# Reordering of the edge phase's first two groups and of its tail across the scalar, vector and tensor engines

A Trainium2 kernel in raw Bass, reviewed for correctness before it was run.

## The reference

~~~python
import numpy as np
import jax
import jax.numpy as jnp
def _softmax(x, axis=-1):
    return jax.nn.softmax(x, axis=axis)
def _gelu(x):
    return jax.nn.gelu(x, approximate=True)
def _silu(x):
    return jax.nn.silu(x)
def _sigmoid(x):
    return jax.nn.sigmoid(x)
def _layernorm(x, axis=-1, eps=1e-05):
    m = jnp.mean(x, axis=axis, keepdims=True)
    v = jnp.var(x, axis=axis, keepdims=True)
    return (x - m) / jnp.sqrt(v + eps)
def _scatter_add(tgt, idx, src, axis=0):
    return tgt.at[idx].add(src)
def _segment_sum(src, seg, n):
    return jax.ops.segment_sum(src, seg, n)
kernel_name = 'mk_gnn_ffn_d1_gnn_r64_a5ac6f'
def setup_inputs(seed: int=0):
    np.random.seed(seed)
    _w = jnp.asarray
    def _rec_inputs():
        import jax
        import jax.numpy as jnp
        _gk = jax.random.key(seed)
        x = -8.776e-05 + 1 * jax.random.normal(jax.random.fold_in(_gk, 1), (10000, 512), jnp.float32)
        src = jax.random.randint(jax.random.fold_in(_gk, 2), (2500,), 0, 10000, jnp.int32)
        dst = jax.random.randint(jax.random.fold_in(_gk, 3), (2500,), 0, 10000, jnp.int32)
        _o = jnp.argsort(dst, stable=True)
        src = src[_o]
        dst = dst[_o]
        edge_attr_128 = 0.000283511 + 1.00007 * jax.random.normal(jax.random.fold_in(_gk, 11), (2500, 128), jnp.float32)
        return (x, src, dst, edge_attr_128)
    x, src, dst, edge_attr_128 = _rec_inputs()
    def _L0_gnn_setup():
        import jax, jax.numpy as jnp
        import numpy as np
        N, E = (10000, 150000)
        HD, ED = (512, 128)
        BN_EPS = 1e-05
        key = jax.random.key(seed)
        ks = jax.random.split(key, 16)
        s = 0.02
        return {'h': jax.random.normal(ks[0], (N, HD), jnp.float32), 'edge_index': jax.random.randint(ks[1], (2, E), 0, N, jnp.int32), 'edge_attr': jax.random.normal(ks[2], (E, ED), jnp.float32), 'W1': jax.random.normal(ks[3], (HD, HD + ED), jnp.float32) * s, 'b1': jnp.zeros((HD,), jnp.float32), 'W2': jax.random.normal(ks[4], (HD, HD), jnp.float32) * s, 'b2': jnp.zeros((HD,), jnp.float32), 'W_ih': jax.random.normal(ks[5], (3 * HD, HD), jnp.float32) * s, 'W_hh': jax.random.normal(ks[6], (3 * HD, HD), jnp.float32) * s, 'b_ih': jnp.zeros((3 * HD,), jnp.float32), 'b_hh': jnp.zeros((3 * HD,), jnp.float32), 'gamma': jnp.ones((HD,), jnp.float32), 'beta': jnp.zeros((HD,), jnp.float32), 'run_mean': jnp.zeros((HD,), jnp.float32), 'run_var': jnp.ones((HD,), jnp.float32)}
    _L0_gnn_all = _L0_gnn_setup()
    _L0_gnn_in = {k: v for k, v in _L0_gnn_all.items() if k in ('W1', 'b1', 'W2', 'b2', 'W_ih', 'W_hh', 'b_ih', 'b_hh', 'gamma', 'beta', 'run_mean', 'run_var')}
    del _L0_gnn_all
    def _L0_ffn_setup():
        import jax, jax.numpy as jnp
        import numpy as np
        S, B, D, F, E, K = (1024, 2, 512, 32, 8, 2)
        key = jax.random.key(seed)
        ks = jax.random.split(key, 12)
        s = lambda *sh: 1.0 / np.sqrt(sh[0])
        inp = {'x': jax.random.normal(ks[0], (S, B, D), dtype=jnp.float32), 'Wg': jax.random.normal(ks[1], (D, E), dtype=jnp.float32) * s(D), 'bg': jnp.zeros((E,), dtype=jnp.float32), 'W1': jax.random.normal(ks[2], (E, D, F), dtype=jnp.float32) * s(D), 'b1': jnp.zeros((E, F), dtype=jnp.float32), 'W2': jax.random.normal(ks[3], (E, F, D), dtype=jnp.float32) * s(F), 'b2': jnp.zeros((E, D), dtype=jnp.float32), 'Ws1': jax.random.normal(ks[4], (D, F), dtype=jnp.float32) * s(D), 'bs1': jnp.zeros((F,), dtype=jnp.float32), 'Ws2': jax.random.normal(ks[5], (F, D), dtype=jnp.float32) * s(F), 'bs2': jnp.zeros((D,), dtype=jnp.float32)}
        return inp
    _L0_ffn_all = _L0_ffn_setup()
    _L0_ffn_in = {k: v for k, v in _L0_ffn_all.items() if k in ('Wg', 'bg', 'W1', 'b1', 'W2', 'b2', 'Ws1', 'bs1', 'Ws2', 'bs2')}
    del _L0_ffn_all
    return {'x': x, 'src': src, 'dst': dst, 'edge_attr_128': edge_attr_128, 'L0_gnn_W1': _L0_gnn_in['W1'], 'L0_gnn_b1': _L0_gnn_in['b1'], 'L0_gnn_W2': _L0_gnn_in['W2'], 'L0_gnn_b2': _L0_gnn_in['b2'], 'L0_gnn_W_ih': _L0_gnn_in['W_ih'], 'L0_gnn_W_hh': _L0_gnn_in['W_hh'], 'L0_gnn_b_ih': _L0_gnn_in['b_ih'], 'L0_gnn_b_hh': _L0_gnn_in['b_hh'], 'L0_gnn_gamma': _L0_gnn_in['gamma'], 'L0_gnn_beta': _L0_gnn_in['beta'], 'L0_gnn_run_mean': _L0_gnn_in['run_mean'], 'L0_gnn_run_var': _L0_gnn_in['run_var'], 'L0_ffn_Wg': _L0_ffn_in['Wg'], 'L0_ffn_bg': _L0_ffn_in['bg'], 'L0_ffn_W1': _L0_ffn_in['W1'], 'L0_ffn_b1': _L0_ffn_in['b1'], 'L0_ffn_W2': _L0_ffn_in['W2'], 'L0_ffn_b2': _L0_ffn_in['b2'], 'L0_ffn_Ws1': _L0_ffn_in['Ws1'], 'L0_ffn_bs1': _L0_ffn_in['bs1'], 'L0_ffn_Ws2': _L0_ffn_in['Ws2'], 'L0_ffn_bs2': _L0_ffn_in['bs2']}
def reference(x, src, dst, edge_attr_128, L0_gnn_W1, L0_gnn_b1, L0_gnn_W2, L0_gnn_b2, L0_gnn_W_ih, L0_gnn_W_hh, L0_gnn_b_ih, L0_gnn_b_hh, L0_gnn_gamma, L0_gnn_beta, L0_gnn_run_mean, L0_gnn_run_var, L0_ffn_Wg, L0_ffn_bg, L0_ffn_W1, L0_ffn_b1, L0_ffn_W2, L0_ffn_b2, L0_ffn_Ws1, L0_ffn_bs1, L0_ffn_Ws2, L0_ffn_bs2):
    import jax
    import jax.numpy as jnp
    def _L0_gnn_ref(h, edge_index, edge_attr, W1, b1, W2, b2, W_ih, W_hh, b_ih, b_hh, gamma, beta, run_mean, run_var):
        import jax, jax.numpy as jnp
        import numpy as np
        N, E = (10000, 150000)
        HD, ED = (512, 128)
        BN_EPS = 1e-05
        src, dst = (edge_index[0], edge_index[1])
        m_in = jnp.concatenate([h[src], edge_attr], axis=1)
        m = jax.nn.relu(m_in @ W1.T + b1) @ W2.T + b2
        agg = jax.ops.segment_sum(m, dst, num_segments=h.shape[0])
        gi = agg @ W_ih.T + b_ih
        gh = h @ W_hh.T + b_hh
        i_r, i_z, i_n = jnp.split(gi, 3, axis=1)
        h_r, h_z, h_n = jnp.split(gh, 3, axis=1)
        r = jax.nn.sigmoid(i_r + h_r)
        z = jax.nn.sigmoid(i_z + h_z)
        n = jnp.tanh(i_n + r * h_n)
        h_new = (1.0 - z) * n + z * h
        bn = gamma * (h_new - run_mean) * jax.lax.rsqrt(run_var + BN_EPS) + beta
        return h + bn
    def _L0_ffn_ref(x, Wg, bg, W1, b1, W2, b2, Ws1, bs1, Ws2, bs2):
        import jax, jax.numpy as jnp
        import numpy as np
        S, B, D, F, E, K = (1024, 2, 512, 32, 8, 2)
        gate_logits = jnp.einsum('sbd,de->sbe', x, Wg) + bg
        weights, selected = jax.lax.top_k(gate_logits, K)
        weights = jax.nn.softmax(weights.astype(jnp.float32), axis=-1)
        onehot = jax.nn.one_hot(selected, E, dtype=weights.dtype)
        comb = jnp.einsum('sbk,sbke->sbe', weights, onehot)
        h = jax.nn.relu(jnp.einsum('sbd,edf->sbef', x, W1) + b1)
        y = jnp.einsum('sbef,efd->sbed', h, W2) + b2
        out = jnp.einsum('sbe,sbed->sbd', comb, y)
        hs = jax.nn.relu(jnp.einsum('sbd,df->sbf', x, Ws1) + bs1)
        shared = jnp.einsum('sbf,fd->sbd', hs, Ws2) + bs2
        out = out + 1.0 / K * shared
        return out
    edge_index = jnp.stack([src, dst])
    x = x + _L0_gnn_ref(_layernorm(x, axis=-1), edge_index, edge_attr_128, L0_gnn_W1, L0_gnn_b1, L0_gnn_W2, L0_gnn_b2, L0_gnn_W_ih, L0_gnn_W_hh, L0_gnn_b_ih, L0_gnn_b_hh, L0_gnn_gamma, L0_gnn_beta, L0_gnn_run_mean, L0_gnn_run_var)
    x = x + _L0_ffn_ref(_layernorm(x, axis=-1)[None], L0_ffn_Wg, L0_ffn_bg, L0_ffn_W1, L0_ffn_b1, L0_ffn_W2, L0_ffn_b2, L0_ffn_Ws1, L0_ffn_bs1, L0_ffn_Ws2, L0_ffn_bs2)[0]
    return x
_drawn_inputs = setup_inputs
def setup_inputs(seed=0):
    import zlib
    import numpy as np
    out = dict(_drawn_inputs(seed))
    spreads = {'L0_gnn_b1': (0.0, 0.8),
     'L0_gnn_b2': (0.0, 0.72),
     'L0_gnn_b_ih': (0.0, 0.1),
     'L0_gnn_b_hh': (0.0, 0.316),
     'L0_gnn_gamma': (1.0, 0.2),
     'L0_gnn_beta': (0.0, 0.1),
     'L0_gnn_run_mean': (0.0, 0.1),
     'L0_gnn_run_var': (1.0, 0.2),
     'L0_ffn_bg': (0.0, 0.1),
     'L0_ffn_b1': (0.0, 0.391),
     'L0_ffn_b2': (0.0, 0.275),
     'L0_ffn_bs1': (0.0, 0.519),
     'L0_ffn_bs2': (0.0, 0.403)}
    factors = {'edge_attr_128': 8.0, 'L0_gnn_W1': 5.372, 'L0_gnn_W2': 4.672, 'L0_gnn_W_ih': 4.075}
    for name, (base, spread) in spreads.items():
        noise = np.random.default_rng([zlib.crc32(name.encode()), seed]).standard_normal(out[name].shape)
        drawn = base * np.exp(spread * noise) if base else spread * noise
        out[name] = jnp.asarray(drawn.astype(out[name].dtype))
    for name, factor in factors.items():
        out[name] = (out[name] * factor).astype(out[name].dtype)
    return out
~~~

## The kernel before

This version passed the check below.

Parts that the change does not touch are left out, as marked.

~~~python
import math
import concourse.bass as bass
from concourse import mybir
F32 = mybir.dt.float32
F32R = mybir.dt.float32r
I32 = mybir.dt.int32
U32 = mybir.dt.uint32
ALU = mybir.AluOpType
ACT = mybir.ActivationFunctionType
AX_X = mybir.AxisListType.X
P = 128
EPS = 1e-5
def gnn_ffn(nc, x, src, dst, dst_rows, dst_back, attr_t, w1t, b1, w2, b2, wih_t, whh_t, whh, x_cols, b_ih, b_hh, gamma, beta,
            run_mean, run_var, f1w, bg, eb1, bs1, f2w, out):
    N, D = x.shape
    R, EC = src.shape
    NT = N // R
    E = R * EC
    DK = D // P
    K1 = w1t.shape[0] // P
    G3 = 3 * D
    NE, HE, HS = bg.shape[0], eb1.shape[0], bs1.shape[0]
    HF = HE // NE
    F1 = NE + HE + HS
    KF = 3
    V = HS + NE + 1
    SUP = 4
    NSUP = EC // SUP
    SW = SUP * R
    SUB = 2
    NSUB = (EC - SUP) // SUB
    HW = SUB * R
    GE = (EC + 7) // 8
    assert N == R * NT and EC == SUP * NSUP and HE == (KF - 1) * P and 3 * V <= P
    gates_in = nc.dram_tensor("gates_in", (E + R, G3), F32, kind="Internal").ap()
    bn_rows = nc.dram_tensor("bn_rows", (2, D), F32, kind="Internal").ap()
    mean_row = nc.dram_tensor("mean_row", (1, G3), F32, kind="Internal").ap()
    slot_of_node = nc.dram_tensor("slot_of_node", (N + E, 1), I32, kind="Internal").ap()
    ALIGN = 256
    GS = 2
# ... lines 41 to 79 left out
    bank = [nc.alloc_psum_tensor(f"bank{k}", [P, 512], F32) for k in range(8)]
    def sem(name):
        return nc.alloc_semaphore(name)
# ... lines 83 to 246 left out
    FW = KF - 1
# ... lines 248 to 253 left out
    FIRST, UNROLL = 4, 4
# ... lines 255 to 367 left out
    LOOPS = (NT - 2 - FIRST) // UNROLL
# ... lines 369 to 403 left out
    ROOT = math.sqrt(D)
# ... lines 405 to 440 left out
    HALVES = (slice(0, SUP // 2), slice(SUP // 2, SUP))
# ... lines 442 to 445 left out
    LAST_BANKS = (0, 1, 4, 5, 6, 7)
# ... lines 447 to 464 left out
    with nc.Block() as block:
        @block.sync
        def _(sp):
# ... lines 468 to 470 left out
            def destinations(g):
                sp.wait_ge(same_done, SUP * g)
                sp.dma_start(row_i[:, :], dst_rows[g:g + 1, :].broadcast_to((R, SW))).then_inc(row_in, 16)
            def store(c):
                sp.wait_ge(g_added, 3 * (c + 1))
# ... lines 476 to 487 left out
            sp.dma_start(w2_raw[:, :, :], w2v).then_inc(w2_in, 16)
            sp.dma_start(row_i[:, :], dst_rows[0:1, :].broadcast_to((R, SW))).then_inc(row_in, 16)
            sp.dma_start(b2_col[:, :], b2).then_inc(b2_in, 16)
            for k in range(2):
                sp.dma_start(wih_raw[:, k, :], wihv[:, k, :]).then_inc(wih_in[k], 16)
            sp.dma_start(ig_bias[:, :], bcast(b_ih)).then_inc(bias_in, 16)
            sp.dma_start(ig_bhh[:, :], bcast(b_hh[0:2 * D])).then_inc(bias_in, 16)
            for k in range(2, DK):
                sp.dma_start(wih_raw[:, k, :], wihv[:, k, :]).then_inc(wih_in[k], 16)
            sp.dma_start(all_dst_i[:, :], dst_back.broadcast_to((R, E))).then_inc(all_dst_in, 16)
            attributes(1)
            for n, of in enumerate((gamma, beta, run_mean, run_var)):
# ... lines 500 to 505 left out
            sp.dma_start(bn_rows.rearrange("n (p k) -> p n k", p=P), bn_cols[:, 0:2, :]).then_inc(bn_out, 16)
            sp.wait_ge(bias_done, 1)
            sp.dma_start(gates_in[0:R, :], ig_bias[:, :]).then_inc(bias_stored, 16)
            for g in range(1, NSUP - 1):
                if g == 1:
# ... lines 511 to 524 left out
                if g == 2:
# ... lines 526 to 529 left out
                    for n, to in enumerate((bn_scale, bn_shift)):
                        sp.dma_start(to[:, :], bn_rows[n:n + 1, :].broadcast_to((R, D))).then_inc(bn_back, 16)
            sp.wait_ge(rows_summed, G3 // P)
            sp.dma_start(mean_row.rearrange("o (p t) -> p (o t)", p=P), mean_cols[:, :]).then_inc(bn_out, 16)
            for j in range(2):
                store(SUP * (NSUP - 2) + j)
            sp.wait_ge(bn_out, 32)
            sp.dma_start(whh_mean[:, :], mean_row.broadcast_to((P, G3))).then_inc(mean_back, 16)
            sp.wait_ge(l1, EC)
            sp.wait_ge(msg_done, EC)
# ... lines 540 to 554 left out
            sp.wait_ge(agg, EC)
            sp.dma_start(f1_raw[:, :, 0:F1], f1v).then_inc(f1_in, 16)
            sp.dma_start(f2_raw[:, :, :], f2v[:, 0:FW, :]).then_inc(f2_in, 16)
            sp.dma_start(f2_last[:, :], f2v[:, FW, :]).then_inc(f2_in, 16)
# ... lines 559 to 565 left out
        def _(pool):
# ... lines 567 to 572 left out
            def carry(c):
# ... lines 574 to 584 left out
                pool.indirect_dma_start(out=out_of(c), out_offset=None, in_=gates_in[0:R + ahead * R, :],
                                        in_offset=bass.IndirectOffsetOnAxis(ap=carry_at[:, c:c + 1], axis=0),
                                        ).then_inc(carried[s], 16)
            def front(g, of=slice(0, SUP)):
                n = fronts(g) if of.stop == SUP else g + 1
                pool.wait_ge(var_e, n)
# ... lines 591 to 636 left out
            pool.wait_ge(bn_step, 4)
            pool.tensor_tensor(bn_beta, bn_beta, bn_mean, ALU.subtract).then_inc(bn_step, 1)
            entered = 0
            for g in range(1, NSUP):
# ... lines 641 to 663 left out
        def _(act):
            def hi_of(hi, raw):
                return act.activation(hi, raw, ACT.Copy)
            def normalise(g, of=slice(0, SUP)):
                act.wait_ge(nmr_ready, 1 if g == 0 and of.start == 0 else fronts(g))
                for j in range(SUP)[of]:
# ... lines 670 to 675 left out
            def transposed_hi(g, j):
                wait_from(act, l1, DK * g)
                act.wait_ge(t_e, SUP * g + j + 1)
                act.activation(m_hi[:, 0:DK, j * R:(j + 1) * R],
                               bank_of_rows(g, j)[:, 0:DK * R].rearrange("p (k r) -> p k r", k=DK),
                               ACT.Copy).then_inc(t_hi, 1)
            def messages_hi(g, j):
                act.wait_ge(msg_done, SUP * g + j + 1)
                wait_from(act, agg, DK * g)
                act.activation(msg_hi[:, j, :], msg_raw[:, j, :], ACT.Relu).then_inc(msg_hi_done, 1)
            def sums_hi(g, f):
                act.wait_ge(agg, DK * g + f + 1)
                wait_from(act, g_prod, 3 * SUP * g)
                act.activation(a_hi[:, f, :], bank_of_sums(g, f)[:, 0:SW], ACT.Copy).then_inc(a_hi_done, 1)
            def wih_hi_of(k):
                act.wait_ge(wih_in[k], 16)
                if k == DK - 1:
                    act.wait_ge(bias_done, 1)
                hi_of(wih_hi[:, k, :], wih_raw[:, k, :]).then_inc(wih_hi_done, 1)
            def fused_hi(q, i):
                act.wait_ge(fused_prod, 3 + DK * (q + 1))
                act.activation(wih_hi[:, i, q * D:(q + 1) * D], bank_of_fused(q, i)[:, :], ACT.Copy)\
                    .then_inc(fused_hi_done, 1)
            for n, at in enumerate((slice(0, 3), slice(3, K1))):
                act.wait_ge(w1_in[n], 16)
                hi_of(w1_hi[:, at, :], w1_raw[:, at, :]).then_inc(w1_hi_done, 1)
            attributes_hi(0)
            for of in HALVES:
                normalise(0, of)
            for j in range(SUP):
                transposed_hi(0, j)
            act.wait_ge(w2_in, 16)
            hi_of(w2_hi[:, :, :], w2_raw[:, :, :]).then_inc(w2_hi_done, 1)
            act.wait_ge(b2_in, 16)
            hi_of(b2_hi[:, :, :], b2_col[:, :].unsqueeze(2).broadcast_to((P, DK, P))).then_inc(w2_hi_done, 1)
            for j in range(2):
                messages_hi(0, j)
            wih_hi_of(0)
            messages_hi(0, 2)
            for of in HALVES:
                normalise(1, of)
            messages_hi(0, 3)
            for j in range(2):
                transposed_hi(1, j)
            attributes_hi(1)
            for j in range(2, SUP):
                transposed_hi(1, j)
            for f in range(DK):
                sums_hi(0, f)
            wih_hi_of(1)
            for j in range(2):
                messages_hi(1, j)
                wih_hi_of(2 + j)
            for j in range(2, SUP):
                messages_hi(1, j)
            for q in range(3):
                act.wait_ge(fused_prod, q + 1)
                act.activation(v_row[:, q * D:(q + 1) * D], bank_of_v(q)[:, :], ACT.Copy).then_inc(fused_hi_done, 1)
            normalise(2)
            attributes_hi(2)
            for q in range(3):
                for i in range(DK):
                    fused_hi(q, i)
            for j in range(SUP):
                transposed_hi(2, j)
            for f in range(DK):
                sums_hi(1, f)
            def sums_of_whh(n):
                act.wait_ge(rows_in, 16 * (n + 1))
                for i in range(3):
                    at = 3 * n + i
                    act.activation(whh_rows[:, i, :], whh_rows[:, i, :], ACT.Copy, scale=1.0 / D,
                                   accum_out=mean_cols[:, at:at + 1]).then_inc(rows_summed, 1)
            for g in range(2, NSUP):
                for j in range(2):
# ... lines 751 to 770 left out
            act.wait_ge(f1_in, 16)
            act.activation(f1_hi[:, :, 0:F1], f1_raw[:, :, 0:F1], ACT.Copy).then_inc(f_hi_done, 1)
            first_norm(act, Period(0, -FIRST - 1))
            first_rows(act, Period(0, -FIRST - 1))
            act.wait_ge(f2_in, 32)
            act.activation(f2_hi[:, 0:FW, :], f2_raw[:, :, :], ACT.Copy).then_inc(f_hi_done, 1)
            act.activation(warm[:, :], eps_col[:, :], ACT.Sigmoid)
        @block.vector
        def _(dve):
            def lo_of(lo, raw, hi):
                return dve.tensor_tensor(lo, raw, hi.bitcast(F32), ALU.subtract)
            def stats(g, of=slice(0, SUP)):
                if g > 0:
                    dve.wait_ge(nmr_ready, fronts(g - 1))
# ... lines 785 to 791 left out
                dve.tensor_scalar(nm_e[:, of], mv_e[:, of, 0], -1.0, None, ALU.mult)
                dve.tensor_scalar(ve_e[:, of], mv_e[:, of, 1], EPS, None, ALU.add).then_inc(var_e, 1)
            def wih_lo_of(k):
                dve.wait_ge(wih_hi_done, k + 1)
                lo_of(wih_lo[:, k, :], wih_raw[:, k, :], wih_hi[:, k, :]).then_inc(wih_lo_done, 1)
            def attributes_lo(g):
                dve.wait_ge(attr_hi, g + 1)
                lo_of(m_lo[:, K1 - 1, :], m_raw[:, K1 - 1, :], m_hi[:, K1 - 1, :]).then_inc(attr_lo, 1)
            def transposed_lo(g, j):
                dve.wait_ge(t_hi, SUP * g + j + 1)
                dve.tensor_tensor(m_lo[:, 0:DK, j * R:(j + 1) * R],
                                  bank_of_rows(g, j)[:, 0:DK * R].rearrange("p (k r) -> p k r", k=DK),
                                  m_hi[:, 0:DK, j * R:(j + 1) * R].bitcast(F32), ALU.subtract).then_inc(t_lo, 1)
            def compare(g):
                if g == 0:
                    dve.wait_ge(dst_f_done, 4)
                dve.wait_ge(row_in, 16 * (g + 1))
                wait_from(dve, agg, DK * g)
                for i in range(SUP):
                    of = slice(0, SW) if g == 0 else slice(i // SUB * HW, (i // SUB + 1) * HW)
                    dve.tensor_scalar(same[:, i, 0:of.stop - of.start], row_i[:, of],
                                      dst_f[:, SUP * g + i:SUP * g + i + 1], None, ALU.is_equal).then_inc(same_done, 1)
                dve.wait_ge(same_done, SUP * (g + 1))
                of = SW if g == 0 else HW
                dve.tensor_reduce(deg[:, SUP * g:SUP * (g + 1)], same[:, :, 0:of].bitcast(F32), AX_X, ALU.add)\
                    .then_inc(deg_done, 1)
            def messages(g, j):
                dve.wait_ge(l1, SUP * g + j + 1)
                wait_from(dve, agg, DK * g)
                dve.tensor_tensor(msg_raw[:, j, :], bank[j % 2][0:R, :], b1_row[:, :], ALU.add)\
                    .then_inc(msg_done, 1)
            def messages_lo(g, j):
                dve.wait_ge(msg_hi_done, SUP * g + j + 1)
                dve.scalar_tensor_tensor(msg_lo[:, j, :], msg_raw[:, j, :], 0.0, msg_hi[:, j, :].bitcast(F32),
                                         ALU.max, ALU.subtract).then_inc(msg_lo_done, 1)
            def fused_lo(q):
                for i in range(DK):
                    dve.wait_ge(fused_hi_done, 3 + DK * q + i + 1)
                    at = slice(q * D, (q + 1) * D)
                    dve.tensor_tensor(wih_lo[:, i, at], bank_of_fused(q, i)[:, :], wih_hi[:, i, at].bitcast(F32),
                                      ALU.subtract).then_inc(fused_lo_done, 1)
            def sums_lo(g, of=slice(0, DK)):
                for f in range(DK)[of]:
                    dve.wait_ge(a_hi_done, DK * g + f + 1)
                    dve.tensor_tensor(a_lo[:, f, :], bank_of_sums(g, f)[:, 0:SW], a_hi[:, f, :].bitcast(F32),
                                      ALU.subtract).then_inc(a_lo_done, 1)
            def take_gates(c, q):
                at = slice(q * D, (q + 1) * D)
                if q == 0:
                    dve.wait_ge(deg_done, c // SUP + 1)
                    dve.wait_ge(fused_hi_done, 3)
                dve.wait_ge(g_prod, 3 * c + q + 1)
                dve.scalar_tensor_tensor(bank_of(c, q)[0:R, :], v_row[:, at], deg[:, c:c + 1], bank_of(c, q)[0:R, :],
                                         ALU.mult, ALU.add).then_inc(g_deg, 1)
                before = ig_bias[:, at]
                if c >= SUP:
                    before = out_of(c)[:, at]
                    if q == 0:
                        dve.wait_ge(carried[slot_of(c)], 16 * carries(c))
                elif q == 0 and c >= GS:
                    dve.wait_ge(g_stored[c % GS], 16 * (c // GS))
                dve.wait_ge(g_deg, 3 * c + q + 1)
                dve.tensor_tensor(out_of(c)[:, at], bank_of(c, q)[0:R, :], before, ALU.add).then_inc(g_added, 1)
            def find(q):
                dve.max_index(found[:, 8 * q:8 * q + 8], dst_f[:, 8 * q:8 * q + 8], all_dst[:, 0:E])\
                    .then_inc(found_all, 1)
            def find_before(n):
                dve.max_index(group_found[:, n, :], gval[:, n, :], all_dst[:, E - SW - n * HW:E + EC])\
                    .then_inc(found_all, 1)
            def last_places():
                dve.wait_ge(iotas, 8)
                dve.wait_ge(found_all, GE + NSUB)
                dve.tensor_copy(found_f[:, :], found[:, :]).then_inc(place_step, 1)
                dve.tensor_copy(group_found_f[:, :, :], group_found[:, :, :]).then_inc(group_step, 1)
                eights = dst_f[:, :].rearrange("p (q i) -> p q i", i=8)
                dve.tensor_tensor(paired[:, :, :, :], eights.unsqueeze(3).broadcast_to((R, GE, 8, 8)),
                                  eights.unsqueeze(2).broadcast_to((R, GE, 8, 8)), ALU.is_equal).then_inc(place_step, 1)
                twos = gval[:, :, 0:SUB]
                dve.tensor_tensor(group_paired[:, :, :, :],
# ... lines 871 to 873 left out
                dve.wait_ge(place_step, 2)
                dve.tensor_scalar(found_f[:, :], found_f[:, :], -1.0, float(E), ALU.mult, ALU.add).then_inc(place_step, 1)
                dve.wait_ge(group_step, 2)
                dve.tensor_tensor(group_found_f[:, :, :], group_base[:, :, :], group_found_f[:, :, :],
                                  ALU.subtract).then_inc(group_step, 1)
                dve.wait_ge(place_step, 3)
                dve.tensor_tensor(paired[:, :, :, :], paired[:, :, :, :],
                                  found_f[:, :].rearrange("p (q i) -> p q i", i=8).unsqueeze(2)
                                  .broadcast_to((R, GE, 8, 8)), ALU.mult).then_inc(place_step, 1)
                dve.wait_ge(group_step, 3)
                dve.tensor_tensor(group_paired[:, :, :, :], group_paired[:, :, :, :],
# ... lines 885 to 893 left out
                dve.tensor_tensor(is_last[:, :], last_place[:, 0:EC], own_end[:, :], ALU.is_equal).then_inc(last_done, 1)
                dve.tensor_tensor(to_node[:, :], dst_f[:, 0:EC], spare_node[:, :], ALU.subtract).then_inc(last_done, 1)
                dve.wait_ge(group_step, 5)
                dve.tensor_scalar(has_earlier[:, SUP:EC], group_place[:, SUP:EC], 0.0, None, ALU.is_gt)\
# ... lines 898 to 905 left out
                dve.wait_ge(last_done, 3)
                dve.tensor_tensor(node_at[:, :], to_node[:, :], spare_node[:, :], ALU.add).then_inc(targets, 1)
                dve.wait_ge(group_step, 8)
                dve.tensor_tensor(to_row[:, SUP:EC], to_row[:, SUP:EC], spare_row[:, SUP:EC], ALU.add)\
                    .then_inc(group_step, 1)
                dve.wait_ge(group_step, 9)
                dve.tensor_scalar(carry_at[:, SUP:EC], to_row[:, SUP:EC], float(R - 1), None, ALU.add).then_inc(targets, 1)
            dve.memset(dst_f[:, :], -1.0).then_inc(dst_f_done, 1)
            dve.memset(gval[:, :, :], -1.0).then_inc(dst_f_done, 1)
            def w1_lo_of(n, at):
                dve.wait_ge(w1_hi_done, n + 1)
                lo_of(w1_lo[:, at, :], w1_raw[:, at, :], w1_hi[:, at, :]).then_inc(w1_lo_done, 1)
            w1_lo_of(0, slice(0, 3))
            for of in HALVES:
                stats(0, of)
            w1_lo_of(1, slice(3, K1))
            attributes_lo(0)
            for j in range(SUP):
                transposed_lo(0, j)
            dve.wait_ge(w2_hi_done, 1)
            lo_of(w2_lo[:, :, :], w2_raw[:, :, :], w2_hi[:, :, :]).then_inc(w2_lo_done, 1)
            dve.wait_ge(dst_in, 16)
            dve.wait_ge(dst_f_done, 2)
            dve.tensor_copy(dst_f[:, 0:EC], dst_i[:, :]).then_inc(dst_f_done, 1)
            dve.tensor_copy(gval[:, :, 0:SUB], dst_i[:, SUP:EC].rearrange("p (g j) -> p g j", j=SUB)).then_inc(dst_f_done, 1)
            dve.wait_ge(b2_in, 16)
            dve.wait_ge(w2_hi_done, 2)
            dve.tensor_tensor(b2_lo[:, :, :], b2_col[:, :].unsqueeze(2).broadcast_to((P, DK, P)),
                              b2_hi[:, :, :].bitcast(F32), ALU.subtract).then_inc(w2_lo_done, 1)
            dve.wait_ge(b1_in, 16)
            messages(0, 0)
            stats(1)
            messages(0, 1)
            messages_lo(0, 0)
            compare(0)
            messages(0, 2)
            messages_lo(0, 1)
            messages(0, 3)
            messages_lo(0, 2)
            messages_lo(0, 3)
            for j in range(2):
                transposed_lo(1, j)
            attributes_lo(1)
            for j in range(2, SUP):
                transposed_lo(1, j)
            dve.wait_ge(bias_in, 32)
            dve.tensor_tensor(ig_bias[:, 0:2 * D], ig_bias[:, 0:2 * D], ig_bhh[:, :], ALU.add).then_inc(bias_done, 1)
            sums_lo(0)
            dve.wait_ge(bias_done, 1)
            for k in range(2):
                wih_lo_of(k)
            messages(1, 0)
            compare(1)
            messages(1, 1)
            messages_lo(1, 0)
            wih_lo_of(2)
            messages(1, 2)
            messages_lo(1, 1)
            wih_lo_of(3)
            messages(1, 3)
            messages_lo(1, 2)
            messages_lo(1, 3)
            stats(2)
            dve.wait_ge(bn_in, 64)
            dve.tensor_scalar(bn_cols[:, 3, :], bn_cols[:, 3, :], EPS, None, ALU.add).then_inc(bn_step, 1)
            attributes_lo(2)
            dve.wait_ge(all_dst_in, 16)
            dve.tensor_copy(all_dst[:, 0:E], all_dst_i[:, :]).then_inc(all_dst_done, 1)
            dve.tensor_copy(all_dst[:, E:E + EC], dst_f[:, 0:EC]).then_inc(all_dst_done, 1)
            dve.wait_ge(all_dst_done, 2).then_inc(held["dve"], 1)
            for n in range(GE):
                find(n)
            fused_lo(0)
            for n in range(NSUB // 2):
                find_before(n)
            fused_lo(1)
            for n in range(NSUB // 2, NSUB):
                find_before(n)
            fused_lo(2)
            for q in range(3):
                take_gates(0, q)
            last_places()
            for c in range(1, SUP):
                for j in (2 * c - 2, 2 * c - 1):
                    if j < SUP:
                        transposed_lo(2, j)
                for q in range(3):
                    take_gates(c, q)
            sums_lo(1)
            for g in range(2, NSUP):
                messages(g, 0)
                compare(g)
                messages(g, 1)
                messages_lo(g, 0)
                messages_lo(g, 1)
                if g + 1 < NSUP:
                    stats(g + 1)
                for j in range(2):
                    for q in range(3):
                        take_gates(SUP * (g - 1) + j, q)
                messages(g, 2)
                messages(g, 3)
                messages_lo(g, 2)
                messages_lo(g, 3)
                for j in range(2, SUP):
                    if g + 1 < NSUP:
                        if j == 2:
                            attributes_lo(g + 1)
# ... lines 1014 to 1024 left out
            dve.tensor_scalar(is_lo[:, 1:2], is_lo[:, 0:1], -1.0, None, ALU.mult).then_inc(f2_step, 1)
            dve.wait_ge(f2_step, 5)
            def centre(k):
                dve.wait_ge(whh_in[k], 16)
                dve.tensor_tensor(whh_raw[:, k, :], whh_raw[:, k, :], whh_mean[:, :], ALU.subtract)\
                    .then_inc(whh_centred, 1)
            def whh_lo_of(k):
                dve.wait_ge(whh_hi_done, k + 1)
                lo_of(whh_lo[:, k, :], whh_raw[:, k, :], whh_hi[:, k, :]).then_inc(whh_lo_done, 1)
            last = EC - SUP
            for j in range(2):
                x_low(dve, Period(0, j - FIRST - 1))
            dve.wait_ge(mean_back, 16)
            for k in range(DK - 1):
                centre(k)
            for q in range(3):
                take_gates(last, q)
            whh_lo_of(0)
            for q in range(3):
                take_gates(last + 1, q)
                if q < 2:
                    whh_lo_of(q + 1)
            centre(DK - 1)
            for q in range(3):
                take_gates(last + 2, q)
                if q == 1:
                    whh_lo_of(DK - 1)
            for q in range(3):
                take_gates(last + 3, q)
                if q == 0:
                    dve.wait_ge(f_hi_done, 1)
                    dve.tensor_tensor(f1_lo[:, :, 0:F1], f1_raw[:, :, 0:F1], f1_hi[:, :, 0:F1].bitcast(F32), ALU.subtract)\
                        .then_inc(f_lo_done, 1)
            dve.wait_ge(f2_in, 32)
            dve.tensor_copy(f2_last_hi[:, :], f2_last[:, :]).then_inc(f2_step, 1)
            dve.wait_ge(f_hi_done, 2)
            dve.tensor_tensor(f2_lo[:, :, :], f2_raw[:, :, :], f2_hi[:, 0:FW, :].bitcast(F32), ALU.subtract)\
                .then_inc(f_lo_done, 1)
            dve.wait_ge(f2_step, 6)
            dve.scalar_tensor_tensor(f2_hi[:, FW, :], f2_last_hi[:, :].bitcast(F32), is_lo[:, 1:2], f2_last[:, :],
                                     ALU.mult, ALU.add).then_inc(f_lo_done, 1)
        @block.tensor
        def _(pe):
            def transposes(g, j):
                pe.wait_ge(h_e, SUP * g + j + 1)
                if g > 0:
                    pe.wait_ge(t_lo, SUP * g + j - 1)
                for k in range(DK):
                    last = pe.transpose(bank_of_rows(g, j)[:, k * R:(k + 1) * R], xs[:, j, k * P:(k + 1) * P],
                                        ident[0:R, 0:R])
                last.then_inc(t_e, 1)
            def layer1(g, tiles=range(SUP)):
                for j in tiles:
                    if j == 0:
                        pe.wait_ge(attr_lo, g + 1)
                    pe.wait_ge(t_lo, SUP * g + j + 1)
                    if j < 2:
                        wait_from(pe, a_lo_done, DK * (g - 1) + j + 1)
                    else:
                        pe.wait_ge(msg_done, SUP * g + j - 1)
                    n = 0
                    for k in range(K1):
                        if g == 0 and j == 0 and k in (0, 3):
                            pe.wait_ge(w1_lo_done, 1 + k // 3)
                        for m, w in ((m_hi, w1_hi), (m_hi, w1_lo), (m_lo, w1_hi)):
                            last = pe.matmul(bank[j % 2][0:R, :], m[:, k, j * R:(j + 1) * R], w[:, k, :],
                                             start=n == 0, stop=n == 3 * K1 - 1)
                            n += 1
                    last.then_inc(l1, 1)
            def fused_weights():
                pe.wait_ge(w2_lo_done, 2)
                pe.wait_ge(a_lo_done, DK)
                for q in range(3):
                    n = 0
                    for k in range(DK):
                        if q == 0:
                            pe.wait_ge(wih_lo_done, k + 1)
                        for b, w in ((b2_hi, wih_hi), (b2_hi, wih_lo), (b2_lo, wih_hi)):
                            last = pe.matmul(bank_of_v(q)[:, :], b[:, k, :], w[:, k, q * D:(q + 1) * D],
                                             start=n == 0, stop=n == 3 * DK - 1)
                            n += 1
                    last.then_inc(fused_prod, 1)
                for q in range(3):
                    if q == 0:
# ... lines 1109 to 1111 left out
                    for i in range(DK):
# ... lines 1113 to 1115 left out
                        for k in range(DK):
                            for a, w in ((w2_hi, wih_hi), (w2_hi, wih_lo), (w2_lo, wih_hi)):
                                last = pe.matmul(bank_of_fused(q, i)[:, :], a[:, k, i * P:(i + 1) * P],
                                                 w[:, k, q * D:(q + 1) * D], start=n == 0, stop=n == 3 * DK - 1)
                                n += 1
                        last.then_inc(fused_prod, 1)
            def sums(g):
                pe.wait_ge(same_done, SUP * (g + 1))
                pe.wait_ge(msg_lo_done, SUP * (g + 1))
                tiles = SUP if g == 0 else SUB
                for f in range(DK):
                    if 0 < g < NSUP - 1 and f >= 2:
                        pe.wait_ge(t_lo, SUP * (g + 1) + f + 1)
                    for first in range(0, SUP, tiles):
                        n = 0
                        for i in range(first, first + tiles):
                            for m in (msg_hi, msg_lo):
# ... lines 1133 to 1135 left out
                                n += 1
                    last.then_inc(agg, 1)
            def product(g, j):
                if j == 0 and g < NSUP - 1:
                    pe.wait_ge(a_lo_done, DK * (g + 1))
                c = SUP * g + j
                for q in range(3):
# ... lines 1143 to 1145 left out
                    for k in range(DK):
# ... lines 1147 to 1149 left out
                            pe.wait_ge(a_lo_done, DK * g + k + 1)
                        for a, w in ((a_hi, wih_hi), (a_hi, wih_lo), (a_lo, wih_hi)):
                            last = pe.matmul(to[0:R, :], a[:, k, j * R:(j + 1) * R], w[:, k, q * D:(q + 1) * D],
                                             start=n == 0, stop=n == 3 * DK - 1)
                            n += 1
                    last.then_inc(g_prod, 1)
            def keep_running(n):
                for _ in range(n):
                    pe.transpose(bank[7][:, 0:P], ident[:, :], ident[:, :])
            pe.wait_ge(consts, 2)
            keep_running(14)
            for j in range(SUP):
                transposes(0, j)
            keep_running(8)
            layer1(0)
            for j in range(SUP):
                transposes(1, j)
            sums(0)
            layer1(1)
            fused_weights()
            for j in range(SUP):
                product(0, j)
                if j < 2:
                    transposes(2, 2 * j)
                    transposes(2, 2 * j + 1)
            sums(1)
            for g in range(2, NSUP):
                for j in (0, 2):
                    layer1(g, (j, j + 1))
                    if j == 2 and g + 1 < NSUP:
                        transposes(g + 1, 0)
                        transposes(g + 1, 1)
                    product(g - 1, j)
                    if j == 2 and g + 1 < NSUP:
# ... lines 1184 to 1217 left out
        def _(pool):
# ... lines 1219 to 1239 left out
            def body(p):
# ... lines 1241 to 1260 left out
                if p.has(-2):
                    s = p.slot(-2)
                    pool.wait_ge(extra_hi_done, t - 1)
                    pool.tensor_tensor(hid[:, s, HE + 2 * V:HE + 3 * V], extra[:, :], hid[:, s, HE:HE + V],
                                       ALU.subtract).then_inc(extra_lo_done, 1)
                if p.has(1):
                    s = p.slot(1)
                    pool.wait_ge(x_h_done, t + 2)
                    wait_from(pool, x1_done, t)
                    pool.tensor_tensor(x_h_b[:, s, :], x_h[:, s, :], bn_shift[:, :], ALU.add).then_inc(x_h_b_done, 1)
                if p.has(2) and not p.early(2):
                    pool.wait_ge(gates_loaded[p.slot(0)], 16 * (p.turn(0) + 1))
                    slots(p, 2)
                if p.has(0):
# ... lines 1275 to 1280 left out
                    pool.wait_ge(r_hn_done, t + 1)
                    pool.tensor_tensor(n_pre[:, :], r_hn[:, :], gates[:, s, 2 * D:G3], ALU.add).then_inc(n_pre_done, 1)
                if p.has(0):
                    s = p.slot(0)
                    pool.wait_ge(n_done, t + 1)
                    pool.wait_ge(h_done, t + 1)
                    wait_from(pool, z_h_n_done, t)
                    pool.tensor_tensor(h_n[:, :], h[:, s, :], n_gate[:, s, :], ALU.subtract).then_inc(h_n_done, 1)
                if p.has(2):
                    norm(p, 2, 1)
# ... lines 1291 to 1298 left out
        def _(act):
            def body(p):
# ... lines 1301 to 1307 left out
                if p.has(-2):
# ... lines 1309 to 1311 left out
                    act.activation(hid[:, s, HE:HE + 2 * V].bitcast(F32R).rearrange("p (q v) -> p q v", q=2),
                                   extra[:, :].unsqueeze(1).broadcast_to((R, 2, V)), ACT.Copy).then_inc(extra_hi_done, 1)
                if p.has(-1):
                    s = p.slot(-1)
# ... lines 1316 to 1338 left out
                if p.has(-1):
# ... lines 1340 to 1342 left out
                    wait_from(act, extra_lo_done, t - 1)
                    act.activation(extra[:, 0:HS], f1[:, NE + HE:F1], ACT.Relu, scale=0.5).then_inc(shared_done, 1)
                    act.wait_ge(gap_done, t)
                    wait_from(act, comb2_done, t - 1)
# ... lines 1347 to 1350 left out
        def _(dve):
            def products_of_n(dve, p):
# ... lines 1353 to 1356 left out
                dve.scalar_tensor_tensor(hn[:, s, :], b_n[0:R, :], rstd[1][:, p.slot4(1):p.slot4(1) + 1],
                                         hn_bias[:, :], ALU.mult, ALU.add).then_inc(hn_done, 1)
            def first_products(dve, p):
                dve.wait_ge(iotas, 9)
# ... lines 1361 to 1363 left out
            def body(p):
# ... lines 1365 to 1369 left out
                if p.has(0):
# ... lines 1371 to 1374 left out
                    dve.scalar_tensor_tensor(z_pre[:, :], b_z[0:R, :], rstd[1][:, p.slot4(0):p.slot4(0) + 1],
                                             gates[:, s, D:2 * D], ALU.mult, ALU.add).then_inc(z_pre_done, 1)
                if p.has(-2):
                    dve.wait_ge(hid_hi_done, t - 1)
# ... lines 1379 to 1381 left out
                if p.has(-1):
                    dve.wait_ge(f1_prod, t)
                    dve.tensor_tensor(f1, f1, f1_bias[:, :], ALU.add).then_inc(f1_done, 1)
                    dve.wait_ge(f1_done, t).then_inc(held["dve"], 1)
                    dve.max(top[:, :], f1[:, 0:NE]).then_inc(top_done, 1)
                    dve.wait_ge(top_done, t)
                    wait_from(dve, weight_done, 2 * (t - 1))
                    dve.tensor_scalar(gap[:, :], top[:, 0:1], top[:, 1:2], None, ALU.subtract).then_inc(gap_done, 1)
                    dve.max_index(top_i[:, :], top[:, :], f1[:, 0:NE]).then_inc(top_i_done, 1)
                if p.has(0):
# ... lines 1392 to 1395 left out
                    dve.wait_ge(z_h_n_done, t + 1)
                    dve.tensor_tensor(chain, chain, n_gate[:, s, :], ALU.add).then_inc(h_new_done, 1)
                    dve.wait_ge(h_new_done, t + 1)
                    dve.tensor_tensor(chain, chain, bn_scale[:, :], ALU.mult).then_inc(scaled_done, 1)
                    dve.wait_ge(scaled_done, t + 1)
                    dve.wait_ge(x_h_b_done, t + 1)
                    wait_from(dve, y_done, t - 3)
                    dve.tensor_tensor(x1[:, p.slot4(0), :], chain, x_h_b[:, s, :], ALU.add).then_inc(x1_done, 1)
                    dve.wait_ge(x1_done, t + 1)
                    dve.bn_stats(st[2][:, :], x1[:, p.slot4(0), :]).then_inc(st_done[2], 1)
                    statistics(dve, p, 0, 2)
                    mean_var(dve, p, 0, 2)
                if p.has(-1):
# ... lines 1409 to 1418 left out
                    wait_from(dve, extra_lo_done, t - 1)
                    dve.tensor_tensor(extra[:, HS:HS + NE], comb1, comb2[:, :], ALU.add).then_inc(comb_done, 1)
                    dve.wait_ge(comb_done, t)
                    wait_from(dve, hid_turned, t - 2)
# ... lines 1423 to 1503 left out
def kernel(x, src, dst, edge_attr_128, L0_gnn_W1, L0_gnn_b1, L0_gnn_W2, L0_gnn_b2, L0_gnn_W_ih, L0_gnn_W_hh,
# ... lines 1505 to 1538 left out
    args = [nc.dram_tensor(k, v.shape, mybir.dt.from_np(v.dtype), kind="ExternalInput").ap()
            for k, v in arrays.items()]
    out = nc.dram_tensor("out", tuple(np.asarray(x).shape), F32, kind="ExternalOutput").ap()
# ... lines 1542 to 1545 left out
~~~

## The change

The change tightens the start of the edge phase. Normalisation of group 1, the rounding of `W_ih` and the hi/lo split of group 0's sums are interleaved so that the tensor engine gets its operands sooner, and the transposes of group 1 are split around `sums(0)`. The degree reduction is taken out of `compare` into `count`, so that the one-hot matrices reach the tensor engine earlier and the reduction fills a later gap on the vector engine. At the tail, `take_gates` is split into its bias half and its carried half, so that useful work runs while the carried rows are still arriving.

~~~diff
--- before.py
+++ after.py
@@ -709,25 +709,24 @@
             act.wait_ge(b2_in, 16)
             hi_of(b2_hi[:, :, :], b2_col[:, :].unsqueeze(2).broadcast_to((P, DK, P))).then_inc(w2_hi_done, 1)
             for j in range(2):
                 messages_hi(0, j)
-            wih_hi_of(0)
+            normalise(1, HALVES[0])
             messages_hi(0, 2)
-            for of in HALVES:
-                normalise(1, of)
             messages_hi(0, 3)
             for j in range(2):
                 transposed_hi(1, j)
+            normalise(1, HALVES[1])
             attributes_hi(1)
+            wih_hi_of(0)
+            for f in range(DK):
+                sums_hi(0, f)
+                if f < 2:
+                    wih_hi_of(f + 1)
             for j in range(2, SUP):
                 transposed_hi(1, j)
-            for f in range(DK):
-                sums_hi(0, f)
-            wih_hi_of(1)
-            for j in range(2):
-                messages_hi(1, j)
-                wih_hi_of(2 + j)
-            for j in range(2, SUP):
+            wih_hi_of(3)
+            for j in range(SUP):
                 messages_hi(1, j)
             for q in range(3):
                 act.wait_ge(fused_prod, q + 1)
                 act.activation(v_row[:, q * D:(q + 1) * D], bank_of_v(q)[:, :], ACT.Copy).then_inc(fused_hi_done, 1)
@@ -810,8 +809,9 @@
                 for i in range(SUP):
                     of = slice(0, SW) if g == 0 else slice(i // SUB * HW, (i // SUB + 1) * HW)
                     dve.tensor_scalar(same[:, i, 0:of.stop - of.start], row_i[:, of],
                                       dst_f[:, SUP * g + i:SUP * g + i + 1], None, ALU.is_equal).then_inc(same_done, 1)
+            def count(g):
                 dve.wait_ge(same_done, SUP * (g + 1))
                 of = SW if g == 0 else HW
                 dve.tensor_reduce(deg[:, SUP * g:SUP * (g + 1)], same[:, :, 0:of].bitcast(F32), AX_X, ALU.add)\
                     .then_inc(deg_done, 1)
@@ -834,16 +834,18 @@
                 for f in range(DK)[of]:
                     dve.wait_ge(a_hi_done, DK * g + f + 1)
                     dve.tensor_tensor(a_lo[:, f, :], bank_of_sums(g, f)[:, 0:SW], a_hi[:, f, :].bitcast(F32),
                                       ALU.subtract).then_inc(a_lo_done, 1)
-            def take_gates(c, q):
+            def add_bias_of_edges(c, q):
                 at = slice(q * D, (q + 1) * D)
                 if q == 0:
                     dve.wait_ge(deg_done, c // SUP + 1)
                     dve.wait_ge(fused_hi_done, 3)
                 dve.wait_ge(g_prod, 3 * c + q + 1)
                 dve.scalar_tensor_tensor(bank_of(c, q)[0:R, :], v_row[:, at], deg[:, c:c + 1], bank_of(c, q)[0:R, :],
                                          ALU.mult, ALU.add).then_inc(g_deg, 1)
+            def add_to_carried(c, q):
+                at = slice(q * D, (q + 1) * D)
                 before = ig_bias[:, at]
                 if c >= SUP:
                     before = out_of(c)[:, at]
                     if q == 0:
@@ -851,8 +853,11 @@
                 elif q == 0 and c >= GS:
                     dve.wait_ge(g_stored[c % GS], 16 * (c // GS))
                 dve.wait_ge(g_deg, 3 * c + q + 1)
                 dve.tensor_tensor(out_of(c)[:, at], bank_of(c, q)[0:R, :], before, ALU.add).then_inc(g_added, 1)
+            def take_gates(c, q):
+                add_bias_of_edges(c, q)
+                add_to_carried(c, q)
             def find(q):
                 dve.max_index(found[:, 8 * q:8 * q + 8], dst_f[:, 8 * q:8 * q + 8], all_dst[:, 0:E])\
                     .then_inc(found_all, 1)
             def find_before(n):
@@ -927,45 +932,48 @@
             dve.wait_ge(dst_in, 16)
             dve.wait_ge(dst_f_done, 2)
             dve.tensor_copy(dst_f[:, 0:EC], dst_i[:, :]).then_inc(dst_f_done, 1)
             dve.tensor_copy(gval[:, :, 0:SUB], dst_i[:, SUP:EC].rearrange("p (g j) -> p g j", j=SUB)).then_inc(dst_f_done, 1)
-            dve.wait_ge(b2_in, 16)
-            dve.wait_ge(w2_hi_done, 2)
-            dve.tensor_tensor(b2_lo[:, :, :], b2_col[:, :].unsqueeze(2).broadcast_to((P, DK, P)),
-                              b2_hi[:, :, :].bitcast(F32), ALU.subtract).then_inc(w2_lo_done, 1)
             dve.wait_ge(b1_in, 16)
             messages(0, 0)
-            stats(1)
+            compare(0)
             messages(0, 1)
             messages_lo(0, 0)
-            compare(0)
+            stats(1)
             messages(0, 2)
             messages_lo(0, 1)
             messages(0, 3)
             messages_lo(0, 2)
             messages_lo(0, 3)
             for j in range(2):
                 transposed_lo(1, j)
+            dve.wait_ge(bias_in, 32)
+            dve.tensor_tensor(ig_bias[:, 0:2 * D], ig_bias[:, 0:2 * D], ig_bhh[:, :], ALU.add).then_inc(bias_done, 1)
             attributes_lo(1)
+            wih_lo_of(0)
+            for f in range(DK):
+                sums_lo(0, slice(f, f + 1))
+                if f < 2:
+                    wih_lo_of(f + 1)
             for j in range(2, SUP):
                 transposed_lo(1, j)
-            dve.wait_ge(bias_in, 32)
-            dve.tensor_tensor(ig_bias[:, 0:2 * D], ig_bias[:, 0:2 * D], ig_bhh[:, :], ALU.add).then_inc(bias_done, 1)
-            sums_lo(0)
             dve.wait_ge(bias_done, 1)
-            for k in range(2):
-                wih_lo_of(k)
+            wih_lo_of(3)
             messages(1, 0)
             compare(1)
             messages(1, 1)
             messages_lo(1, 0)
-            wih_lo_of(2)
+            count(0)
             messages(1, 2)
             messages_lo(1, 1)
-            wih_lo_of(3)
+            dve.wait_ge(b2_in, 16)
+            dve.wait_ge(w2_hi_done, 2)
+            dve.tensor_tensor(b2_lo[:, :, :], b2_col[:, :].unsqueeze(2).broadcast_to((P, DK, P)),
+                              b2_hi[:, :, :].bitcast(F32), ALU.subtract).then_inc(w2_lo_done, 1)
             messages(1, 3)
             messages_lo(1, 2)
             messages_lo(1, 3)
+            count(1)
             stats(2)
             dve.wait_ge(bn_in, 64)
             dve.tensor_scalar(bn_cols[:, 3, :], bn_cols[:, 3, :], EPS, None, ALU.add).then_inc(bn_step, 1)
             attributes_lo(2)
@@ -994,8 +1002,9 @@
             sums_lo(1)
             for g in range(2, NSUP):
                 messages(g, 0)
                 compare(g)
+                count(g)
                 messages(g, 1)
                 messages_lo(g, 0)
                 messages_lo(g, 1)
                 if g + 1 < NSUP:
@@ -1036,26 +1045,28 @@
                 x_low(dve, Period(0, j - FIRST - 1))
             dve.wait_ge(mean_back, 16)
             for k in range(DK - 1):
                 centre(k)
-            for q in range(3):
-                take_gates(last, q)
+            for j in range(2):
+                for q in range(3):
+                    take_gates(last + j, q)
+            centre(DK - 1)
             whh_lo_of(0)
             for q in range(3):
-                take_gates(last + 1, q)
+                add_bias_of_edges(last + 2, q)
                 if q < 2:
                     whh_lo_of(q + 1)
-            centre(DK - 1)
+            whh_lo_of(DK - 1)
+            add_bias_of_edges(last + 3, 0)
+            dve.wait_ge(f_hi_done, 1)
+            dve.tensor_tensor(f1_lo[:, :, 0:F1], f1_raw[:, :, 0:F1], f1_hi[:, :, 0:F1].bitcast(F32), ALU.subtract)\
+                .then_inc(f_lo_done, 1)
+            add_bias_of_edges(last + 3, 1)
             for q in range(3):
-                take_gates(last + 2, q)
-                if q == 1:
-                    whh_lo_of(DK - 1)
+                add_to_carried(last + 2, q)
+            add_bias_of_edges(last + 3, 2)
             for q in range(3):
-                take_gates(last + 3, q)
-                if q == 0:
-                    dve.wait_ge(f_hi_done, 1)
-                    dve.tensor_tensor(f1_lo[:, :, 0:F1], f1_raw[:, :, 0:F1], f1_hi[:, :, 0:F1].bitcast(F32), ALU.subtract)\
-                        .then_inc(f_lo_done, 1)
+                add_to_carried(last + 3, q)
             dve.wait_ge(f2_in, 32)
             dve.tensor_copy(f2_last_hi[:, :], f2_last[:, :]).then_inc(f2_step, 1)
             dve.wait_ge(f_hi_done, 2)
             dve.tensor_tensor(f2_lo[:, :, :], f2_raw[:, :, :], f2_hi[:, 0:FW, :].bitcast(F32), ALU.subtract)\
@@ -1066,9 +1077,11 @@
         @block.tensor
         def _(pe):
             def transposes(g, j):
                 pe.wait_ge(h_e, SUP * g + j + 1)
-                if g > 0:
+                if g == 1:
+                    pe.wait_ge(t_lo, j + 1)
+                elif g > 1:
                     pe.wait_ge(t_lo, SUP * g + j - 1)
                 for k in range(DK):
                     last = pe.transpose(bank_of_rows(g, j)[:, k * R:(k + 1) * R], xs[:, j, k * P:(k + 1) * P],
                                         ident[0:R, 0:R])
@@ -1161,11 +1174,13 @@
             for j in range(SUP):
                 transposes(0, j)
             keep_running(8)
             layer1(0)
-            for j in range(SUP):
+            for j in range(2):
                 transposes(1, j)
             sums(0)
+            for j in range(2, SUP):
+                transposes(1, j)
             layer1(1)
             fused_weights()
             for j in range(SUP):
                 product(0, j)
~~~

## The check

The check is the build for the chip, then a run in the instruction-level simulator with its race detector on. The run must end, and the outputs must be finite and agree with the reference within bounds. The ways it can end:

A. it passes
B. a data race: two accesses to the same memory (SBUF, PSUM or DRAM) that nothing orders, a PSUM bank conflict among them
C. a semaphore race: a wait that different increments can meet, or an increment or clear that is not ordered with a wait and can change what the wait sees
D. deadlock or hang: instructions wait on each other for ever, whether the build finds the cycle, the simulator stops, or the run times out
E. NaN or inf turns up in an output or on the way
F. wrong values: finite, but they differ from the reference by more than the check allows
G. a read of memory that was never written or still holds another tile's data, or an access out of bounds
H. the build refuses the kernel: no space, an operand or instruction that the hardware rules do not allow, or a check of the builder such as low-precision accumulation
I. the chip stops the program with an error

## The review, before the run

Sizes: R=125, EC=20, SUP=4, NSUP=5, SW=500, SUB=2, HW=250, DK=4.

**Least trusted place: `same` between `compare` and `count`.** `compare(g)` writes `same[:, i, 0:of.stop - of.start]`. There is no index on g, and `wait_from(dve, agg, DK * g)` confirms that one buffer serves every group. Before, the `tensor_reduce` into `deg` directly followed the compares of its own group. The vector stream now reads `messages(1, 0)`, `compare(1)`, `messages(1, 1)`, `messages_lo(1, 0)`, `count(0)`. `compare(1)` overwrites columns 0:250 of all four tiles, and then `count(0)` reduces columns 0:500.

Ordering: `count(0)` waits for `same_done` >= 4, which `compare(0)` met long ago. The writes of `compare(1)` raise it from 4 to 8, and nothing waits for 8 before the read.
- `messages(1, 1)` waits for `l1` >= 6. The PE waits behind that (`a_lo_done`, `t_lo`, `attr_lo`) all precede `compare(1)`.
- `messages_lo(1, 0)` waits for `msg_hi_done` >= 5, which goes back to `messages(1, 0)`, also before `compare(1)`.

So this is a read after write on the vector engine with no covering semaphore. The Trainium skill ("VectorE: DVE Perf Modes") says the drain does not make such a read safe with no semaphore, though it also says one intervening op removes the stale read. The kernel itself waits on its own semaphores across long gaps. `deg_done` and `dst_f_done` serve vector-to-vector order only, which suggests the detector demands it.

Values: even if the accesses run in program order, `deg[:, 0:4]` is wrong. For tiles 0 and 1, the first half holds group 1's counts and the second half is nearly all zero. For tiles 2 and 3, group 1's count (at least 1) is added to group 0's own count in columns 250:500, so a degree of 1 becomes at least 2. `add_bias_of_edges` multiplies this by `v_row`, whose spread is about sqrt(512)·0.72·0.0815 ≈ 1.3. About 250 edges get a gate error of that size.

**Second doubt: `transposes(1, j)`.** The wait drops to `t_lo` >= j+1, already implied by `layer1(0)`, which needs 4. This is safe only if `bank_of_rows(1, j)` uses four banks. If two alternated, `transposes(1, 2)` could overwrite rows that `transposed_lo(1, 0)` has not read. The function is not shown, but the chosen count fits four banks.

**Deadlock, start.**
- `normalise(1, HALVES[0])` needs `stats(1)`, which follows `messages(0, 1)` and `messages_lo(0, 0)`. Both are fed by ACT work that stands earlier.
- - `transposes(1, 2)` needs `normalise(1, HALVES[1])`, which needs `transposes(1, 0)` and `(1, 1)`; these precede `sums(0)`.
- `sums(0)` needs `same_done` 4 and `msg_lo_done` 4, both early.
- `fused_weights` needs `w2_lo_done` 2. `b2_lo` now comes before `messages(1, 3)` and waits on nothing later. No cycle.

**Counts.** The orders of `wih_hi_done`, `wih_lo_done`, `a_hi_done`, `a_lo_done`, `t_hi` and `t_lo` still match their k, f and j thresholds. `count(1)` runs before `compare(2)` and waits for 8, so it is right. In the later loop `count(g)` follows `compare(g)` directly.

**Bias buffer.** `wih_hi_of(3)` still waits for `bias_done`, and `wih_lo_of(3)` follows it. `wih_lo_of(0)` to `(2)` now precede the vector engine's own wait. ACT guards only k = 3, so this looks safe.

**Tail.** `g_deg` and `g_added` still rise in c, q order. `add_bias_of_edges(last + 3, ...)` for q = 0 and 1 precedes `add_to_carried(last + 2, ...)`. With six `LAST_BANKS`, tile 19 should reuse the banks of tile 17, already added. `f1_lo` now precedes the adds of tile 18, and the visible wait before the f1 load is only `agg` >= EC. A store of tile 18 hidden ahead of that load would hang, but this is unlikely.

Shapes and dtypes are unchanged, and no new memory is read unwritten.

Chances: A 3%, B 53%, C 1%, D 4%, E 1%, F 36%, G 1%, H 1%, I 0%.

Forecast: B

## The result

The version failed with a data race.

~~~text
RaceCondition: Single-core race (core 0)
READ(same_72) without proper synchronization with prior op WRITE(same_72) which is DVE instruction #62, but this READ is only synchronized with DVE instructions through #61.
Prior Instruction I-1013 : DVE TensorScalarPtr wait:S[agg]>=4 out=[dt.float32r@same_72_set:[[2048, 128], [1, 256]]] in=[dt.int32@row_i_80_set:[[512, 128], [1, 256]], dt.float32@dst_f_93_set+4:[[24, 128], [1, 1]]] op0=AluOpType.is_equal reverse0=False op1=AluOpType.bypass reverse1=False apply_transpose=False is_tensor_scalar_addr=False is_scalar_tensor_tensor=False is_tensor_tensor_scan=False negate_second_output=False  update:S[same_done]++1
Current Instruction I-1023 : DVE TensorReduce wait:S[same_done]>=4 out=[dt.float32@deg_98_set:[[20, 128], [1, 4]]] in=[dt.float32@same_72_set:[[2048, 128], [512, 4], [1, 512]]] op=AluOpType.add axis=AxisListType.X  update:S[deg_done]++1
~~~

## The repair

A later version passed the same check. Against the failing version:

~~~diff
--- before.py
+++ after.py
@@ -800,18 +800,19 @@
                 dve.wait_ge(t_hi, SUP * g + j + 1)
                 dve.tensor_tensor(m_lo[:, 0:DK, j * R:(j + 1) * R],
                                   bank_of_rows(g, j)[:, 0:DK * R].rearrange("p (k r) -> p k r", k=DK),
                                   m_hi[:, 0:DK, j * R:(j + 1) * R].bitcast(F32), ALU.subtract).then_inc(t_lo, 1)
             def compare(g):
                 if g == 0:
                     dve.wait_ge(dst_f_done, 4)
                 dve.wait_ge(row_in, 16 * (g + 1))
                 wait_from(dve, agg, DK * g)
+                wait_from(dve, deg_done, g)
                 for i in range(SUP):
                     of = slice(0, SW) if g == 0 else slice(i // SUB * HW, (i // SUB + 1) * HW)
                     dve.tensor_scalar(same[:, i, 0:of.stop - of.start], row_i[:, of],
                                       dst_f[:, SUP * g + i:SUP * g + i + 1], None, ALU.is_equal).then_inc(same_done, 1)
             def count(g):
                 dve.wait_ge(same_done, SUP * (g + 1))
                 of = SW if g == 0 else HW
                 dve.tensor_reduce(deg[:, SUP * g:SUP * (g + 1)], same[:, :, 0:of].bitcast(F32), AX_X, ALU.add)\
                     .then_inc(deg_done, 1)
@@ -953,22 +954,22 @@
             for f in range(DK):
                 sums_lo(0, slice(f, f + 1))
                 if f < 2:
                     wih_lo_of(f + 1)
             for j in range(2, SUP):
                 transposed_lo(1, j)
             dve.wait_ge(bias_done, 1)
             wih_lo_of(3)
             messages(1, 0)
-            compare(1)
+            count(0)
             messages(1, 1)
             messages_lo(1, 0)
-            count(0)
+            compare(1)
             messages(1, 2)
             messages_lo(1, 1)
             dve.wait_ge(b2_in, 16)
             dve.wait_ge(w2_hi_done, 2)
             dve.tensor_tensor(b2_lo[:, :, :], b2_col[:, :].unsqueeze(2).broadcast_to((P, DK, P)),
                               b2_hi[:, :, :].bitcast(F32), ALU.subtract).then_inc(w2_lo_done, 1)
             messages(1, 3)
             messages_lo(1, 2)
             messages_lo(1, 3)
~~~

## Which parts matter

Each of these was run through the same check:

- only the part of the repair at lines 809 to 809 (from `for i in range(SUP):`) of the failing version: deadlocked ("DeadlockException: Deadlock detected! / simulate(): machine quiescent with 45 timeline(s) still parked — deadlock: /   core 0 I-1014: parked on SemWait { wait: SyncWait { sync_type: semaphore, id: 166, ant_name: Some("deg_done"), wait_mode: sem_ge_imm, wait_value: Some(1), wait_reg: None }, receive_overhead_ns: 7 }")
- only the part of the repair at lines 962 to 965 (from `compare(1)`) of the failing version: failed with a data race ("RaceCondition: Single-core race (core 0) / WRITE(same_72) without proper synchronization with prior op READ(same_72) which is DVE instruction #62, but this WRITE is only synchronized with DVE instructions through #61. / Prior Instruction I-1012 : DVE TensorReduce wait:S[same_done]>=4 out=[dt.float32@deg_98_set:[[20, 128], [1, 4]]] in=[dt.float32@same_72_set:[[2048, 128], [512, 4], [1, 512]]] op=AluOpType.add axis=AxisListType.X  update:S[deg_done]++1")

## Why

The cause is a single scratch buffer, `same`, which every group writes and which has no index on `g`. The other cause is a reduction taken out of the function that filled that buffer.

**Order of events.** Before the change, `compare(g)` ended with the reduction into `deg`, so each group was counted right after its own compares. The change moves that reduction into `count(g)` and puts the vector stream in this order: `messages(1, 0)`, `compare(1)`, `messages(1, 1)`, `messages_lo(1, 0)`, `count(0)`. So `compare(1)` overwrites `same` before `count(0)` has read group 0.

**The message, decoded.**
- The prior write waits for `agg` >= 4, which is `DK * g` with g = 1. Its scalar sits at `dst_f` offset 4, and its output has width 256 with no offset. It is the i = 0 instruction of `compare(1)`.
- The read waits for `same_done` >= 4 and writes four columns of `deg` from offset 0. It is `count(0)`.
- The threshold of 4 was already met by the four increments of `compare(0)`. `compare(1)` raises the semaphore from 4 to 8, and `count(0)` waits for none of that.
- "Only synchronized … through #61" fits the waits in between. `messages_lo(1, 0)` waits for `msg_hi_done` >= 5. The scalar engine gives that fifth increment after `msg_done` >= 5, and the fifth `msg_done` comes from `messages(1, 0)`. That instruction directly precedes `compare(1)`.

**More than a missing wait.** In plain program order the degrees are wrong too. `compare(0)` fills columns 0:512 of all four tiles, `compare(1)` replaces columns 0:256, and `count(0)` then sums 0:512. The result mixes group 1's matches with half of group 0's. Raising the wait in `count(0)` to 8 would order the two accesses and still leave `deg[:, 0:4]` wrong (not run).

**The repair.** Two parts matter, and neither passes alone.
- The move puts `count(0)` after `messages(1, 0)` and `compare(1)` after `messages_lo(1, 0)`. The read now comes first and sees group 0's data. This cures the wrong value and the reported read after write. Run alone, it failed with the reverse race: the write of `same` was not ordered after the reduction, which is now #62, and the waits again reach only #61.
- `wait_from(dve, deg_done, g)` in `compare` orders the overwrite after the reduction of the earlier group. Run alone, it deadlocked. `compare(1)` stands earlier in the vector queue and needs `deg_done` >= 1. `count(0)`, the first instruction to raise it, stands later in the same in-order queue. The waiter blocks its own holder.

Together they pass. In `compare(1)` the existing `wait_from(dve, agg, DK * g)` covers the tensor engine's use of `same` in `sums(0)`. It says nothing about `count(0)`, which stands after the vector work that `sums(0)` waits for.

**What had nothing to do with it.** The repair keeps these parts of the change, and the repaired version passes: the new order of the `W_ih` splits and normalisations, `transposes(1, j)` with its lower `t_lo` threshold, the later `b2_lo`, and the split of `take_gates` at the tail.

**Not settled.** No run shows the output of the failing version, so the size of the error from wrong degrees is unknown.

## On a chip

Yes, by the code: the vector engine's queue is in order, so `count(0)` would sum columns that `compare(1)` had already overwritten, and the degrees scaled by `v_row` would be wrong (not run). The missing wait itself may do no further harm, since the Trainium skill's page "VectorE: DVE Perf Modes" reports that one intervening vector instruction removed the stale read in the cases it measured, and two stand between here; this pair of instructions is not among those cases.

## The review in hindsight

The review was right in letter and place. The deciding step was to notice that `same` has no group index and then to read the vector stream in order: "`compare(1)` overwrites columns 0:250 of all four tiles, and then `count(0)` reduces columns 0:500." It then traced the waits of `messages(1, 1)` and `messages_lo(1, 0)` and found that both reach back only to work before `compare(1)`. That is what the tool reported as "#61".

It also saw that program order gives wrong values, and it weighed B against F on whether the detector demands a semaphore within one engine. The waits on `deg_done` and `dst_f_done`, which order the vector engine against itself, pointed the right way.

One real flaw is the sizes. It stated R=125, SW=500 and HW=250 as facts, while the message shows 128 partitions, a width of 512 and halves of 256. The argument does not depend on them. The estimate "About 250 edges get a gate error of that size" does rest on them and on an edge layout that is not printed, so it should have been marked as a guess.

Its second doubt, the lower `t_lo` threshold in `transposes(1, j)`, is closed by the repaired version, which keeps that line and passes.

## What to carry to other kernels

When a function that fills a buffer and then consumes it is cut in two, list every later writer of that buffer and check that the consumer still stands before the next one in the queue. A threshold that only the older writes had to meet says nothing about a newer write that came between. Moving the consumer back was half of the cure here: the next writer must also be ordered after the consumer, which no wait in between did, so an order had to be added, here by a wait on the consumer's semaphore. That wait added without the move deadlocks, because an in-order queue cannot wait for its own later instruction.
